# Start-up of the cross-attention kernel: finer loading and splitting of the layer-1 Q and K weights, bank opening, and the order of the first ScalarE copies

A Trainium2 kernel in raw Bass, reviewed for correctness before it was run.

## The reference

~~~python
import numpy as np
import jax
import jax.numpy as jnp
def _softmax(x, axis=-1):
    return jax.nn.softmax(x, axis=axis)
def _gelu(x):
    return jax.nn.gelu(x, approximate=True)
def _silu(x):
    return jax.nn.silu(x)
def _sigmoid(x):
    return jax.nn.sigmoid(x)
def _layernorm(x, axis=-1, eps=1e-05):
    m = jnp.mean(x, axis=axis, keepdims=True)
    v = jnp.var(x, axis=axis, keepdims=True)
    return (x - m) / jnp.sqrt(v + eps)
def _scatter_add(tgt, idx, src, axis=0):
    return tgt.at[idx].add(src)
def _segment_sum(src, seg, n):
    return jax.ops.segment_sum(src, seg, n)
kernel_name = 'mk_xattn_seq_d2_seqx_r2_c2e7a7'
def setup_inputs(seed: int=0):
    np.random.seed(seed)
    _w = jnp.asarray
    def _rec_inputs():
        import jax
        import jax.numpy as jnp
        _rk = jax.random.key(seed)
        x = -0.000125 + 0.9999 * jax.random.normal(jax.random.fold_in(_rk, 1), (16, 256, 2048), jnp.float32)
        _lenS = 256 - jax.random.randint(jax.random.fold_in(_rk, 7), (16,), 0, max(1, 256 // 4) + 1, jnp.int32)
        _lenS2 = 256 - jax.random.randint(jax.random.fold_in(_rk, 8), (16,), 0, max(1, 256 // 4) + 1, jnp.int32)
        _ctx_4096P = jax.random.normal(jax.random.fold_in(_rk, 11), (16, 16, 2048), jnp.float32)
        _ctx_4096c = jax.random.dirichlet(jax.random.fold_in(_rk, 511), 0.3 * jnp.ones((16,), jnp.float32), (16, 256))
        _ctx_4096t = jnp.einsum('bsk,bkd->bsd', _ctx_4096c, _ctx_4096P)
        _ctx_4096t = _ctx_4096t * jax.lax.rsqrt(jnp.mean(jnp.square(_ctx_4096t)) + 1e-12) * 0.953939
        ctx_4096 = -1.52775e-05 + 0.999936 * (_ctx_4096t + 0.3 * jax.random.normal(jax.random.fold_in(_rk, 611), (16, 256, 2048), jnp.float32))
        _validS = jnp.arange(256)[None, :] < _lenS[:, None]
        _validS2 = jnp.arange(256)[None, :] < _lenS2[:, None]
        _causal = jnp.tril(jnp.ones((256, 256), dtype=bool))
        mask_Bx1x4096_ff1 = jnp.where(jnp.ones((16, 1, 2048), dtype=bool), 1.0, 0.0).astype(jnp.float32)
        return (x, ctx_4096, mask_Bx1x4096_ff1)
    x, ctx_4096, mask_Bx1x4096_ff1 = _rec_inputs()
    def _L0_xattn_setup():
        import jax, jax.numpy as jnp
        import numpy as np
        NUM_HEADS = 8
        EPS = 1e-05
        def _conv1x1(W, b, t):
            return jnp.einsum('oc,bcl->bol', W, t) + b[None, :, None]
        key = jax.random.key(seed)
        ks = jax.random.split(key, 12)
        B, C, E, L = (16, 256, 256, 2048)
        s = lambda k, shape, sc=1.0: jax.random.normal(k, shape, dtype=jnp.float32) * sc
        return {'x': s(ks[0], (B, E, L)), 'y': s(ks[1], (B, C, L)), 'Wq': s(ks[2], (E, C), 0.02), 'bq': jnp.zeros((E,), jnp.float32), 'Wk': s(ks[3], (E, C), 0.02), 'bk': jnp.zeros((E,), jnp.float32), 'Wv': s(ks[4], (E, E), 0.02), 'bv': jnp.zeros((E,), jnp.float32), 'Wo': s(ks[5], (E, E), 0.02), 'bo': jnp.zeros((E,), jnp.float32), 'gn_w': jnp.ones((E,), jnp.float32), 'gn_b': jnp.zeros((E,), jnp.float32)}
    _L0_xattn_all = _L0_xattn_setup()
    _L0_xattn_in = {k: v for k, v in _L0_xattn_all.items() if k in ('Wq', 'bq', 'Wk', 'bk', 'Wv', 'bv', 'Wo', 'bo', 'gn_w', 'gn_b')}
    del _L0_xattn_all
    def _L1_xattn_setup():
        import jax, jax.numpy as jnp
        import numpy as np
        NUM_HEADS = 8
        CHUNK = 64
        EPS = 1e-05
        NEG = -1000000000.0
        def _chunk_attn(q, k, v, masks, W_in, b_in, W_out, b_out):
            N, C, T = q.shape
            H, Dh = (NUM_HEADS, C // NUM_HEADS)
            nc = T // CHUNK
            Wq, Wk, Wv = jnp.split(W_in, 3, axis=0)
            bq, bk, bv = jnp.split(b_in, 3, axis=0)
            def proj(t, W, b):
                t = t.transpose(0, 2, 1) @ W.T + b
                return t.reshape(N, nc, CHUNK, H, Dh)
            qh = proj(q, Wq, bq)
            kh = proj(k, Wk, bk)
            vh = proj(v, Wv, bv)
            scale = 1.0 / jnp.sqrt(jnp.asarray(Dh, q.dtype))
            scores = jnp.einsum('bnqhd,bnkhd->bnhqk', qh, kh) * scale
            km = masks[:, 0, :].reshape(N, nc, CHUNK)
            scores = scores + jnp.where(km[:, :, None, None, :] > 0, 0.0, NEG)
            attn = jax.nn.softmax(scores, axis=-1)
            out = jnp.einsum('bnhqk,bnkhd->bnqhd', attn, vh).reshape(N, T, C)
            out = out @ W_out.T + b_out
            out = out.transpose(0, 2, 1) * masks
            return out
        key = jax.random.key(seed)
        ks = jax.random.split(key, 8)
        N, C, T = (4, 256, 2048)
        x = jax.random.normal(ks[0], (N, C, T), dtype=jnp.float32)
        q = jax.random.normal(ks[1], (N, C, T), dtype=jnp.float32)
        k = jax.random.normal(ks[2], (N, C, T), dtype=jnp.float32)
        v = jax.random.normal(ks[3], (N, C, T), dtype=jnp.float32)
        masks = jnp.ones((N, 1, T), dtype=jnp.float32)
        s = 1.0 / np.sqrt(C)
        W_in = jax.random.normal(ks[4], (3 * C, C), dtype=jnp.float32) * s
        b_in = jnp.zeros((3 * C,), dtype=jnp.float32)
        W_out = jax.random.normal(ks[5], (C, C), dtype=jnp.float32) * s
        b_out = jnp.zeros((C,), dtype=jnp.float32)
        return {'x': x, 'q': q, 'k': k, 'v': v, 'masks': masks, 'W_in': W_in, 'b_in': b_in, 'W_out': W_out, 'b_out': b_out}
    _L1_xattn_all = _L1_xattn_setup()
    _L1_xattn_in = {k: v for k, v in _L1_xattn_all.items() if k in ('W_in', 'b_in', 'W_out', 'b_out')}
    del _L1_xattn_all
    return {'x': x, 'ctx_4096': ctx_4096, 'mask_Bx1x4096_ff1': mask_Bx1x4096_ff1, 'L0_xattn_Wq': _L0_xattn_in['Wq'], 'L0_xattn_bq': _L0_xattn_in['bq'], 'L0_xattn_Wk': _L0_xattn_in['Wk'], 'L0_xattn_bk': _L0_xattn_in['bk'], 'L0_xattn_Wv': _L0_xattn_in['Wv'], 'L0_xattn_bv': _L0_xattn_in['bv'], 'L0_xattn_Wo': _L0_xattn_in['Wo'], 'L0_xattn_bo': _L0_xattn_in['bo'], 'L0_xattn_gn_w': _L0_xattn_in['gn_w'], 'L0_xattn_gn_b': _L0_xattn_in['gn_b'], 'L1_xattn_W_in': _L1_xattn_in['W_in'], 'L1_xattn_b_in': _L1_xattn_in['b_in'], 'L1_xattn_W_out': _L1_xattn_in['W_out'], 'L1_xattn_b_out': _L1_xattn_in['b_out']}
def reference(x, ctx_4096, mask_Bx1x4096_ff1, L0_xattn_Wq, L0_xattn_bq, L0_xattn_Wk, L0_xattn_bk, L0_xattn_Wv, L0_xattn_bv, L0_xattn_Wo, L0_xattn_bo, L0_xattn_gn_w, L0_xattn_gn_b, L1_xattn_W_in, L1_xattn_b_in, L1_xattn_W_out, L1_xattn_b_out):
    import jax
    import jax.numpy as jnp
    def _L0_xattn_ref(x, y, Wq, bq, Wk, bk, Wv, bv, Wo, bo, gn_w, gn_b):
        import jax, jax.numpy as jnp
        import numpy as np
        NUM_HEADS = 8
        EPS = 1e-05
        def _conv1x1(W, b, t):
            return jnp.einsum('oc,bcl->bol', W, t) + b[None, :, None]
        B, E, Lx = x.shape
        H = NUM_HEADS
        Dh = E // H
        q = _conv1x1(Wq, bq, y).reshape(B, H, Dh, -1)
        k = _conv1x1(Wk, bk, y).reshape(B, H, Dh, -1)
        v = _conv1x1(Wv, bv, x).reshape(B, H, Dh, Lx)
        scores = jnp.einsum('bhdl,bhel->bhde', q, k) / jnp.sqrt(jnp.float32(E))
        attn = jax.nn.softmax(scores, axis=-1)
        out = jnp.einsum('bhde,bhel->bhdl', attn, v).reshape(B, E, Lx)
        o = _conv1x1(Wo, bo, out) + x
        mu = jnp.mean(o, axis=(1, 2), keepdims=True)
        var = jnp.var(o, axis=(1, 2), keepdims=True)
        o_hat = (o - mu) * jax.lax.rsqrt(var + EPS)
        return o_hat * gn_w[None, :, None] + gn_b[None, :, None]
    def _L1_xattn_ref(x, q, k, v, masks, W_in, b_in, W_out, b_out):
        import jax, jax.numpy as jnp
        import numpy as np
        NUM_HEADS = 8
        CHUNK = 64
        EPS = 1e-05
        NEG = -1000000000.0
        def _chunk_attn(q, k, v, masks, W_in, b_in, W_out, b_out):
            N, C, T = q.shape
            H, Dh = (NUM_HEADS, C // NUM_HEADS)
            nc = T // CHUNK
            Wq, Wk, Wv = jnp.split(W_in, 3, axis=0)
            bq, bk, bv = jnp.split(b_in, 3, axis=0)
            def proj(t, W, b):
                t = t.transpose(0, 2, 1) @ W.T + b
                return t.reshape(N, nc, CHUNK, H, Dh)
            qh = proj(q, Wq, bq)
            kh = proj(k, Wk, bk)
            vh = proj(v, Wv, bv)
            scale = 1.0 / jnp.sqrt(jnp.asarray(Dh, q.dtype))
            scores = jnp.einsum('bnqhd,bnkhd->bnhqk', qh, kh) * scale
            km = masks[:, 0, :].reshape(N, nc, CHUNK)
            scores = scores + jnp.where(km[:, :, None, None, :] > 0, 0.0, NEG)
            attn = jax.nn.softmax(scores, axis=-1)
            out = jnp.einsum('bnhqk,bnkhd->bnqhd', attn, vh).reshape(N, T, C)
            out = out @ W_out.T + b_out
            out = out.transpose(0, 2, 1) * masks
            return out
        out = _chunk_attn(q, k, v, masks, W_in, b_in, W_out, b_out) + x
        mu = jnp.mean(out, axis=2, keepdims=True)
        var = jnp.mean(jnp.square(out - mu), axis=2, keepdims=True)
        return (out - mu) * jax.lax.rsqrt(var + EPS)
    x = _L0_xattn_ref(x, ctx_4096, L0_xattn_Wq, L0_xattn_bq, L0_xattn_Wk, L0_xattn_bk, L0_xattn_Wv, L0_xattn_bv, L0_xattn_Wo, L0_xattn_bo, L0_xattn_gn_w, L0_xattn_gn_b)
    x = _L1_xattn_ref(x, ctx_4096, ctx_4096, ctx_4096, mask_Bx1x4096_ff1, L1_xattn_W_in, L1_xattn_b_in, L1_xattn_W_out, L1_xattn_b_out)
    return x
_drawn_inputs = setup_inputs
def setup_inputs(seed=0):
    import zlib
    import numpy as np
    out = dict(_drawn_inputs(seed))
    spreads = {'L0_xattn_bq': (0.0, 0.1),
     'L0_xattn_bk': (0.0, 0.1),
     'L0_xattn_bv': (0.0, 0.8),
     'L0_xattn_bo': (0.0, 0.8),
     'L0_xattn_gn_w': (1.0, 0.2),
     'L0_xattn_gn_b': (0.0, 0.8),
     'L1_xattn_b_in': (0.0, 0.443),
     'L1_xattn_b_out': (0.0, 0.8)}
    factors = {}
    for name, (base, spread) in spreads.items():
        noise = np.random.default_rng([zlib.crc32(name.encode()), seed]).standard_normal(out[name].shape)
        drawn = base * np.exp(spread * noise) if base else spread * noise
        out[name] = jnp.asarray(drawn.astype(out[name].dtype))
    for name, factor in factors.items():
        out[name] = (out[name] * factor).astype(out[name].dtype)
    return out
~~~

## The kernel before

This version passed the check below.

Parts that the change does not touch are left out, as marked.

~~~python
import concourse.bass as bass
from concourse import mybir
from contextlib import ExitStack
F32 = mybir.dt.float32
F32R = mybir.dt.float32r
BF16 = mybir.dt.bfloat16
ALU = mybir.AluOpType
ACT = mybir.ActivationFunctionType
AX = mybir.AxisListType
P = 128
SAMPLES, E, L = 16, 256, 2048
HEADS, CHUNK, DH = 8, 64, 32
HALVES = E // P
BT = 512
BLOCKS = L // BT
PAIRS = BT // P
SLOTS = BLOCKS * PAIRS
HP = HEADS // 2
QUADS = BLOCKS // 2
EPS = 1e-5
UPPER = ((0, 0), (0, 1), (1, 1))
W_HALF = 2 * HALVES * E
NEG = -1e9
SCALE0 = 1.0 / E ** 0.5
SCALE1 = 1.0 / DH ** 0.5
OFF_HEAD = -3e38
Q_W, K_W, V_W, O_W = range(4)
C_IDENT, C_HEAD, C_RESID, C_MEAN, C_NEG = 0, P, 2 * P, 2 * P + 2 * E, 3 * P + 2 * E
C_ALL = C_NEG + P
V_BQ0, V_BV0, V_BO0, V_GW, V_GB, V_BQ1, V_BK1, V_BV1, V_BO1 = range(9)
S_GRAM = (1, 2, 4, 5)
S_HL, S_HLT, S_SUM, S_T1, S_SC, S_U, S_M, S_X, S_MX = 5, 6, 7, 8, 9, 10, 11, 11, 12
S_TAIL = 12
BEHIND_VALUES = (1, 3)
IN_SAMPLE = {(3, 0): 1}
IN_FIRST = {(0, 0): 4, (0, 1): 4, (1, 0): 4, (1, 1): 4, (2, 0): 4, (2, 1): 4}
X1_ORDER = ((0, 0), (2, 0), (3, 0), (0, 1), (1, 1), (2, 1), (3, 1))
T_Z, T_STORE = 3, (10, 12, 13, 14)
def build(nc, x, ctx, ctx_t, mask, w0, w1, cols, bk0, consts, out):
# ... lines 40 to 44 left out
    with es:
        def sb(name, shape, dt=F32):
            return es.enter_context(nc.sbuf_tensor(name, shape, dt))
        def sem(name):
            return es.enter_context(nc.semaphore(name))
# ... lines 50 to 74 left out
        blocked = sb("blocked", [P, 2, QUADS, P])
        prob = sb("prob", [P, 2, HP, QUADS, HALVES, P])
        prob_t = sb("prob_t", [P, HP, QUADS, HALVES, 2, CHUNK])
        row_max = sb("row_max", [P, 2, 2, 2 * HEADS])
        row_sum = sb("row_sum", [P, 2, 2, 2 * HEADS])
# ... lines 80 to 112 left out
        s_ps = es.enter_context(nc.psum_tensor("s_ps", [P, HP, QUADS, HALVES, 2, CHUNK], F32))
        pt_ps = s_ps[:, :, :, :, :, :].rearrange("p i f g c k -> p i f g (c k)")
        av_ps = s_ps[:, 0:2].rearrange("p c f g e k -> p c (f g e k)").rearrange("p c (g j q) -> p c g j q", g=HALVES, j=PAIRS)
        pj_ps = [es.enter_context(nc.psum_tensor(f"pj_ps{i}", [P, 512], F32)) for i in range(2)]
        l0_ps = [es.enter_context(nc.psum_tensor(f"l0_ps{i}", [P, 512], F32)) for i in range(2)]
        wqk_in, wvo_in, cols_in, consts_in, w0_in = sem("wqk_in"), sem("wvo_in"), sem("cols_in"), sem("consts_in"), sem("w0_in")
        zeros_set, banks_open, mask_set = sem("zeros_set"), sem("banks_open"), sem("mask_set")
        consts_done = sem("consts_done")
        w_hi_done = sem("w_hi_done")
        w_lo_done = sem("w_lo_done")
        c1_ready, head_ones = sem("c1_ready"), sem("head_ones")
        y_in = [sem(f"y_in{i}") for i in range(2)]
# ... lines 125 to 161 left out
                parts = yt_hl[:, :, :, :].rearrange("p l a c -> p (l a c)").rearrange("p (a i t) -> p a i t", a=2, i=HALVES)
                return parts[:, 0], parts[:, 1]
            return att_hi, att_lo
        def x_parts(n, q):
            if n == SAMPLES - 1 and q in (1, 2):
                return y_hi[:, q - 1], y_lo[:, q - 1]
            return x_hi, x_lo
        def over_samples(eng, body):
            for n in range(SAMPLES):
                body(n, n == 0, n == SAMPLES - 1)
        block = es.enter_context(nc.Block())
        @block.sync
        def _(sp):
            def load_y(n, b):
                if exists(n, 4, b - 2):
                    sp.wait_ge(y_hi_done, count(n, 4, b - 2))
                if exists(n, 4, b - 2):
                    sp.wait_ge(y_lo_done, count(n, 4, b - 2))
                sp.dma_start(y_raw[:, b % 2], y_d[n + b // 4][:, :, (b % 4) * BT:(b % 4 + 1) * BT]).then_inc(y_in[b % 2], 16)
            def load_yt(n, q):
                if exists(n, 4, q - 2):
                    sp.wait_ge(yt_hi_done, count(n, 4, q - 2))
                if exists(n, 4, q - 2):
                    sp.wait_ge(yt_lo_done, count(n, 4, q - 2))
                sp.dma_start(yt_raw[:, q % 2], yt_d[n + q // 4][:, (q % 4) * PAIRS:(q % 4 + 1) * PAIRS, :]).then_inc(yt_in[q % 2], 16)
            def load_x(n, q):
                if exists(n, 4, q - 2):
                    sp.wait_ge(x_hi_done, count(n, 4, q - 2))
                if exists(n, 4, q - 2):
                    sp.wait_ge(x_lo_done, count(n, 4, q - 2))
                sp.dma_start(x_raw[:, q % 2], x_d[n + q // 4][:, :, (q % 4) * BT:(q % 4 + 1) * BT]).then_inc(x_in[q % 2], 16)
            def load_mask_b(n, b):
                if exists(n, 8, 2 * (b - 4) + 1):
                    sp.wait_ge(u_done, count(n, 8, 2 * (b - 4) + 1))
                sp.dma_start(mask_b[:, b % 4], mask[n + b // 4][:, (b % 4) * BT:(b % 4 + 1) * BT].to_broadcast([P, BT])).then_inc(mask_b_in[b % 4], 16)
            def store(n, q):
                if n == SAMPLES - 2 and q >= 2:
                    sp.wait_ge(final_act, q - 1)
                elif q == 1:
                    sp.wait_ge(result_act, n + 1)
                else:
                    sp.wait_ge(final_done, count(n, 3, (0, 1, 1, 2)[q]))
                sp.dma_start(out_d[n][:, :, q * BT:(q + 1) * BT], o_sb[:, :, q * BT:(q + 1) * BT]).then_inc(stored[q], 16)
            w_raw = u_sb[:, :, :].rearrange("p h t -> p (h t)")
            load_y(0, 0)
            sp.dma_start(w_raw[:, 0:W_HALF], w1[:, 0:W_HALF]).then_inc(wqk_in, 16)
            sp.dma_start(col[:, :, :], cols).then_inc(cols_in, 16)
            sp.dma_start(w_raw[:, W_HALF:2 * W_HALF], w1[:, W_HALF:2 * W_HALF]).then_inc(wvo_in, 16)
            load_mask_b(0, 0)
            sp.dma_start(cst[:, :], consts).then_inc(consts_in, 16)
            load_y(0, 1)
            load_yt(0, 0)
            load_yt(0, 1)
            sp.dma_start(w0_sb[:, :, :, :], w0).then_inc(w0_in, 16)
            sp.dma_start(bk_row[:, :], bk0.to_broadcast([P, E])).then_inc(w0_in, 16)
            load_mask_b(0, 1)
            load_y(0, 2)
            load_x(0, 0)
            load_x(0, 1)
            def values_done(n, b):
                if exists(n, 4, b):
                    sp.wait_ge(av_ready, count(n, 4, b))
            def body(n, first, last):
                for s in range(SLOTS):
                    b, j = divmod(s, PAIRS)
                    if not first and s in T_STORE:
                        store(n - 1, T_STORE.index(s))
                    if j == 0:
                        if b in BEHIND_VALUES and not (last and b == BLOCKS - 1):
                            values_done(n, b - 1)
                        if s == S_GRAM[2] and not last:
                            load_yt(n, 4)
                        if not (last and b + 3 >= BLOCKS) and b != 3:
                            load_y(n, b + 3)
                        if not (last and b + 2 >= BLOCKS):
                            load_mask_b(n, b + 2)
                    for first_slot, load in ((S_GRAM[0], load_yt), (S_X, load_x)):
                        q = s - first_slot + 2
                        if last and load == load_x:
                            q = {10: 2, 13: 3}.get(s, 0)
                        if 2 <= q < 6 and not (last and q >= 4) and not (load == load_yt and q == 4):
                            load(n, q)
                    if s == SLOTS - 5 and not last:
                        load_y(n, 6)
            over_samples(sp, body)
            def store_half(q, o):
                sp.dma_start(out_d[SAMPLES - 1][:, o, q * BT:(q + 1) * BT], o_sb[:, o, q * BT:(q + 1) * BT]).then_inc(stored[q], 16)
            for q in range(BLOCKS):
                sp.wait_ge(final_act, 2 + q + 1)
                store_half(q, 0)
            done = 3 * (SAMPLES - 1) - 2
# ... lines 253 to 263 left out
        def _(pe):
            mm = nc.tensor.matmul
            def three_pass(dst, parts, halved=0):
                todo = [(lh[a], rh[c]) for lh, rh in parts for a, c in ((0, 0), (0, 1), (1, 0))]
                for i, (lhs, rhs) in enumerate(todo):
                    for cut in (slice(0, 256), slice(256, 512)) if 1 <= i <= halved else (slice(None),):
                        last = mm(dst[:, cut], lhs, rhs[:, cut], start=i == 0, stop=i == len(todo) - 1)
                return last
# ... lines 272 to 275 left out
            def scores(n, b):
                pe.wait_ge(qkv_copied, count(n, 24, 6 * b + 3))
                pe.wait_ge(mask_set, count(n, 8, 2 * b + 1))
                for f in range(QUADS):
                    for g in range(HALVES):
                        for c in range(2):
                            for h in range(2):
                                t = 4 * f + 2 * h + c
                                cut = slice(t * CHUNK, (t + 1) * CHUNK)
                                for i in range(HP):
                                    rows = slice(DH * i, DH * i + DH)
                                    last = mm(s_ps[64 * h:64 * h + 64, i, f, g, c, :], q_s[rows, g, cut], k_s[rows, g, cut],
                                              start=False, stop=True, skip_group_check=True)
# ... lines 289 to 301 left out
            def values(n, b):
                pe.wait_ge(qkv_copied, count(n, 24, 6 * b + 5))
                pe.wait_ge(pt_copied, count(n, 16, 4 * b + 3))
                for j in range(PAIRS):
                    f, h = divmod(j, 2)
                    for g in range(HALVES):
                        for c in range(2):
                            rows = slice(CHUNK * c, CHUNK * c + CHUNK)
                            for i in range(HP):
                                o = g * P + DH * i
                                last = mm(av_ps[DH * i:DH * i + DH, c, g, j, :], v_s[rows, b % 2, j, o:o + DH],
# ... lines 313 to 316 left out
            def qk(n, b, which, g, weights_late=False):
# ... lines 318 to 328 left out
                if weights_late:
                    for i in range(HALVES):
                        mm(pj_ps[bank][:, :], w1_hi[:, which, i, 0:P], y_hi[:, b % 2, i, :], start=i == 0, stop=False)
                        mm(pj_ps[bank][:, :], w1_hi[:, which, i, 0:P], y_lo[:, b % 2, i, :], start=False, stop=False)
                    pe.wait_ge(w_lo_done, 1)
                    for i in range(HALVES):
                        last = mm(pj_ps[bank][:, :], w1_lo[:, which, i, 0:P], y_hi[:, b % 2, i, :], start=False, stop=i == 1)
# ... lines 336 to 339 left out
            def v(n, b, m):
                pe.wait_ge(qkv_copied, count(n, 24, 6 * b + (2 if m == 0 else 4)))
                for t in range(2):
                    cut = slice((2 * m + t) * P, (2 * m + t + 1) * P)
                    last = three_pass(pj_ps[0][:, t * E:(t + 1) * E],
                                      [((y_hi[:, b % 2, i, cut], y_lo[:, b % 2, i, cut]), wpair(V_W, i, 0, E)) for i in range(HALVES)])
# ... lines 346 to 396 left out
                            for h in range(4):
                                o = i * P + DH * h
                                mm(l0_ps[0][DH * h:DH * h + DH, P + i * DH:P + (i + 1) * DH], y_sum_b[:, k, :], w0_sb[:, K_W, k, o:o + DH],
                                   start=k == 0, stop=k == 1)
                    for i in range(HALVES):
                        for k in range(HALVES):
                            for h in range(4):
                                o = i * P + DH * h
                                last = mm(l0_ps[0][DH * h:DH * h + DH, i * DH:(i + 1) * DH], w0_sb[:, Q_W, k, o:o + DH], t1[:, k, o:o + DH],
                                          start=k == 0, stop=k == 1)
                    last.then_inc(sc0_ready, 1)
                elif s == S_U:
                    pe.wait_ge(a0_done, count(n, 1, 0))
                    for i in range(HALVES):
                        last = mm(l0_ps[1][:, i * E:(i + 1) * E], a0_wide[:, i, :], w0_sb[:, O_W, i, :], start=True, stop=True)
                    last.then_inc(u0_ready, 1)
                elif s == S_M:
                    pe.wait_ge(u0_copied, count(n, 1, 0))
                    for k in range(HALVES):
                        for i in range(HALVES):
                            mm(l0_ps[0][:, k * E:(k + 1) * E], w0_sb[:, V_W, i, k * P:(k + 1) * P], u0[:, i, :], start=i == 0, stop=i == 1)
                    for k in range(HALVES):
                        for i in range(HALVES):
                            last = mm(l0_ps[1][:, k:k + 1], u0[:, i, k * P:(k + 1) * P], col[:, V_BV0, i:i + 1], start=i == 0, stop=i == 1)
                    last.then_inc(m_ready, 1)
            def layer0_output(n, q):
                pe.wait_ge(x_hi_done, count(n, 4, q))
                pe.wait_ge(x_lo_done, count(n, 4, q))
                if q == 0:
                    pe.wait_ge(m_lo_done, count(n, 1, 0))
                for o in range(HALVES):
                    if q == 0 and o == 1:
                        pe.wait_ge(o_bias_done, count(n, 1, 0))
                    if exists(n, 8, 2 * q + o - 2):
                        pe.wait_ge(o_copied, count(n, 8, 2 * q + o - 2))
                    three_pass(l0_ps[o][:, :], [((m_hi[:, i, o * P:(o + 1) * P], m_lo[:, i, o * P:(o + 1) * P]), tuple(x[:, i, :] for x in x_parts(n, q)))
                                                for i in range(HALVES)]).then_inc(mx_ready, 1)
            def mean_over_partitions(n):
                pe.wait_ge(o_aggr, count(n, 1, 0))
                mm(l0_ps[0][:, 0:1], mean_mat, o_mv[:, 0:1], start=True, stop=True).then_inc(mean_ready, 1)
            def variance_over_partitions(n):
                pe.wait_ge(dev_done, count(n, 1, 0))
                mm(l0_ps[0][:, 1:2], mean_mat, o_dev[:, 1:2], start=True, stop=True).then_inc(var_ready, 1)
            pe.wait_ge(zeros_set, 1)
            zeros = prob[:, 0, 0].rearrange("p f g m -> p (f g m)")
            for i in range(5):
                last = mm(s_ps[:, i % HP].rearrange("p f g c k -> p (f g c k)"), zeros[:, 0:P], zeros, start=True, stop=True)
            last.then_inc(banks_open, 1)
            pe.wait_ge(w_hi_done, 1)
            qk(0, 0, Q_W, 0, weights_late=True)
            qk(0, 0, Q_W, 1)
            for g in range(2):
                qk(0, 0, K_W, g)
            pe.wait_ge(w_hi_done, 2)
            pe.wait_ge(w_lo_done, 2)
            for m in range(2):
                v(0, 0, m)
            pe.wait_ge(cols_in, 16)
            pe.wait_ge(wvo_in, 16)
            w_raw = u_sb[:, :, :].rearrange("p h t -> p (h t)")[:, 0:2 * W_HALF].rearrange("p (w h o) -> p w h o", w=4, h=HALVES)
            for o in range(HALVES):
                for i in range(HALVES):
                    last = mm(l0_ps[0][:, o:o + 1], w_raw[:, O_W, i, o * P:(o + 1) * P], col[:, V_BV1, i:i + 1], start=i == 0, stop=i == 1)
            last.then_inc(c1_ready, 1)
            scores(0, 0)
            pe.wait_ge(w0_in, 2 * 16)
            def body(n, first, last):
                for s in range(S_TAIL if last else SLOTS):
                    b, j = divmod(s, PAIRS)
                    ahead = not (last and b + 1 >= BLOCKS)
                    behind = not (first and b == 0)
                    if j == 0:
                        if behind:
                            transpose(n, b - 1, 0)
                        if ahead:
                            qk(n, b + 1, Q_W, 0)
                        if behind:
                            transpose(n, b - 1, 1)
                        if s == S_MX:
                            layer0_output(n, 0)
                        if ahead:
                            qk(n, b + 1, Q_W, 1)
                        if s == S_GRAM[2]:
                            gram_part(n, 2)
                        if s == 0 and not first:
                            mean_over_partitions(n - 1)
                        if behind:
                            values(n, b - 1)
                        if s == 0 and not first:
                            variance_over_partitions(n - 1)
                        if s == S_MX:
                            layer0_output(n, 1)
                    elif j == 1:
                        if ahead:
                            qk(n, b + 1, K_W, 0)
                        if s == S_GRAM[0]:
                            gram_part(n, 0)
                        if ahead:
                            qk(n, b + 1, K_W, 1)
                        if s == S_GRAM[3]:
# ... lines 497 to 540 left out
        def _(act):
            copy = nc.scalar.copy
            def split_y(n, b):
                act.wait_ge(y_in[b % 2], count(n, 2, b // 2, 16))
# ... lines 545 to 553 left out
            def split_yt(n, q):
                act.wait_ge(yt_in[q % 2], count(n, 2, q // 2, 16))
                if exists(n, 4, q - 1):
                    act.wait_ge(gram_ready, count(n, 4, q - 1))
                copy(yt_hl[:, :, 0, :], yt_raw[:, q % 2]).then_inc(yt_hi_done, 1)
            def split_x(n, q):
                act.wait_ge(x_in[q % 2], count(n, 2, q // 2, 16))
# ... lines 561 to 564 left out
                elif exists(n, 8, 2 * (q - 1) + 1):
                    act.wait_ge(mx_ready, count(n, 8, 2 * (q - 1) + 1))
                copy(x_parts(n, q)[0][:, :, :], x_raw[:, q % 2]).then_inc(x_hi_done, 1)
            def copy_q(n, b, g):
                act.wait_ge(qkv_ready, count(n, 24, 6 * b + g))
# ... lines 570 to 573 left out
            def copy_k(n, b, g):
                act.wait_ge(qkv_ready, count(n, 24, 6 * b + 2 + g))
                nc.scalar.activation(k_s[:, g, :], pj_ps[g][:, :], ACT.Identity, bias=col[:, V_BK1, g:g + 1]).then_inc(qkv_copied, 1)
            def copy_v(n, b, m):
                act.wait_ge(qkv_ready, count(n, 24, 6 * b + 4 + m))
                if m == 0:
                    if exists(n, 4, b - 2):
                        act.wait_ge(av_ready, count(n, 4, b - 2))
                copy(v_s[:, b % 2, 2 * m:2 * m + 2, :].rearrange("p t o -> p (t o)"), pj_ps[0][:, :]).then_inc(qkv_copied, 1)
            def copy_pt(n, b, e):
                for i in (2 * e, 2 * e + 1):
                    act.wait_ge(transposed, count(n, 16, 4 * b + i))
                    copy(prob_t[:, i].rearrange("p f g h q -> p (f g h q)"), pt_ps[:, i].rearrange("p f g m -> p (f g m)")).then_inc(pt_copied, 1)
            def exponents(n, u):
                act.wait_ge(shifted, count(n, 8, u))
# ... lines 589 to 591 left out
            def preset_mask(n, u):
# ... lines 593 to 602 left out
                for i in (2 * e, 2 * e + 1):
                    last = copy(pt_ps[:, i], blocked[:, b % 2].unsqueeze(2).to_broadcast([P, QUADS, HALVES, P]))
                last.then_inc(mask_set, 1)
            def group_normed(n, q):
# ... lines 607 to 613 left out
            def copy_att(n, b):
                act.wait_ge(av_ready, count(n, 4, b))
                if BLOCKS * n + b == BLOCKS * SAMPLES - 1:
                    act.wait_ge(gram_ready, count(n, 4, 3))
                elif exists(n, 8, 2 * (b - 1) + 1):
                    act.wait_ge(wout_ready, count(n, 8, 2 * (b - 1) + 1))
                for g in range(HALVES):
                    last = copy(att_parts(n, b)[0][:, g, :].rearrange("p (j c q) -> p c j q", j=PAIRS, c=2), av_ps[:, :, g, :, :])
                last.then_inc(att_hi_done, 1)
            def layer0_exponents(n):
                act.wait_ge(a0_shift, count(n, 1, 0))
                for i in range(HALVES):
                    last = nc.scalar.activation(a0[:, i, :], a0[:, i, :], ACT.Exp, bias=a0_max[:, i:i + 1], scale=SCALE0,
                                                accum_out=a0_sum[:, i:i + 1])
                last.then_inc(a0_exp, 1)
            def copy_output(n, q, halves=(0, 1)):
                if exists(n - 1, 1, 0):
                    act.wait_ge(stored[q], count(n - 1, 1, 0, 16))
                if q == 0:
                    act.wait_ge(o_bias_done, count(n, 1, 0))
                for o in halves:
                    act.wait_ge(mx_ready, count(n, 8, 2 * q + o))
                    nc.scalar.activation(o_sb[:, o, q * BT:(q + 1) * BT], l0_ps[o][:, :], ACT.Identity,
                                         bias=o_bias[:, o:o + 1]).then_inc(o_copied, 1)
            def result(q, o):
                cut = o_sb[:, o, q * BT:(q + 1) * BT]
                return nc.scalar.activation(cut, cut, ACT.Identity, scale=z_rstd[:, o:o + 1], bias=z_neg_shift[:, o:o + 1])
            def normed_half(n, q, o):
                act.wait_ge(o_stats_done, count(n, 8, 2 * q + o))
                cut = o_sb[:, o, q * BT:(q + 1) * BT]
                nc.scalar.activation(cut, cut, ACT.Identity, scale=gn[:, 0, o:o + 1], bias=gn[:, 1, o:o + 1]).then_inc(x1_tail, 1)
            def copy_hl(n):
                act.wait_ge(gram_ready, count(n, 4, 3))
                for i in range(HALVES):
                    last = copy(hl[:, i, :], l0_ps[i][:, E:2 * E])
                last.then_inc(hl_copied, 1)
            def copy_lower(n):
                act.wait_ge(lower_ready, count(n, 1, 0))
                copy(gram[:, 1, 0:P], l0_ps[0][:, E:E + P]).then_inc(gram_done, 1)
            def copy_u0(n):
                act.wait_ge(u0_ready, count(n, 1, 0))
                copy(u0[:, :, :], l0_ps[1][:, :].rearrange("p (i o) -> p i o", i=HALVES)).then_inc(u0_copied, 1)
            w_raw = u_sb[:, :, :].rearrange("p h t -> p (h t)")
            w_hi = w1_hi[:, :, :, :].rearrange("p w h o -> p (w h o)")
            split_y(0, 0)
            act.wait_ge(wqk_in, 16)
            copy(w_hi[:, 0:W_HALF], w_raw[:, 0:W_HALF]).then_inc(w_hi_done, 1)
            act.wait_ge(wvo_in, 16)
            copy(w_hi[:, W_HALF:2 * W_HALF], w_raw[:, W_HALF:2 * W_HALF]).then_inc(w_hi_done, 1)
            act.wait_ge(cols_in, 16)
            for g in range(2):
                copy_q(0, 0, g)
            split_y(0, 1)
            for g in range(2):
                copy_k(0, 0, g)
            preset_mask(0, 0)
            preset_mask(0, 1)
            for m in range(2):
                copy_v(0, 0, m)
            split_yt(0, 0)
            act.wait_ge(w0_in, 2 * 16)
            for h in range(4):
                rows = slice(DH * h, DH * h + DH)
                last = nc.scalar.mul(bk_l[rows, :, :], bk_row[rows, :].rearrange("p (i o) -> p i o", i=HALVES)[:, :, rows], float(L))
            last.then_inc(consts_done, 1)
            def body(n, first, last):
                for s in range(S_TAIL if last else SLOTS):
                    b, j = divmod(s, PAIRS)
                    ahead = not (last and b + 1 >= BLOCKS)
                    behind = not (first and b == 0)
                    if j == 0:
                        if behind:
                            copy_pt(n, b - 1, 0)
                        if ahead:
                            copy_q(n, b + 1, 0)
                        if behind:
                            copy_pt(n, b - 1, 1)
                        if s == S_MX:
                            copy_output(n, 0)
                            split_x(n, 1)
                        if ahead:
                            copy_q(n, b + 1, 1)
                        if behind:
                            exponents(n, 2 * b + 1)
                        else:
                            exponents(0, 0)
                        if s == S_GRAM[3] - 1:
                            split_yt(n, 3)
                        if ahead and behind:
                            preset_mask(n, 2 * (b + 1) + 1)
                        if not first and s == 4:
                            group_normed(n - 1, 1)
                    elif j == 1:
                        if behind:
                            copy_att(n, b - 1)
                        if s == S_MX + 1:
                            copy_output(n, 1)
                        if s == S_MX + 1:
                            split_x(n, 2)
                        if ahead:
                            copy_k(n, b + 1, 0)
                        if not behind:
                            exponents(0, 1)
                            preset_mask(0, 3)
# ... lines 718 to 726 left out
                    elif j == 2:
                        if s == S_SC + 1:
                            layer0_exponents(n)
                        if ahead:
                            copy_v(n, b + 1, 0)
                        if s == S_X - 1:
                            split_x(n, 0)
# ... lines 734 to 749 left out
                        if ahead:
                            copy_v(n, b + 1, 1)
                        if not first and s == S_U:
                            act.wait_ge(z_norm_done, n)
# ... lines 754 to 794 left out
        def _(dve):
# ... lines 796 to 806 left out
            def flags(n, b):
# ... lines 808 to 810 left out
                for h in range(2):
                    rows = slice(64 * h, 64 * h + 64)
                    last = nc.vector.tensor_scalar(blocked[rows, b % 2], mask_b[rows, b % 4, :].rearrange("p (f h m) -> p f h m", f=QUADS, h=2)[:, :, h, :],
                                                   0.0, NEG / SCALE1, ALU.is_le, ALU.mult)
# ... lines 815 to 916 left out
                dve.wait_ge(var_ready, count(n, 1, 0))
                nc.vector.tensor_scalar(o_var[:, :], l0_ps[0][:, 1:2], EPS, None, ALU.add).then_inc(gn_step, 1)
            def stats_of_z(n, q):
                dve.wait_ge(z_done, count(n, 4, q))
                for o in range(HALVES):
                    nc.vector.bn_stats(z_stats[:, o, q, :], o_sb[:, o, q * BT:(q + 1) * BT]).then_inc(z_stats_done, 1)
            def join_half(n, q, o):
                if (q, o) == (1, 0):
                    dve.wait_ge(x1_own, 1)
                else:
                    dve.wait_ge(x1_tail, X1_ORDER.index((q, o)) + 1)
                dve.wait_ge(u_done, count(n, 8, 2 * q + o))
                cut = slice(q * BT, (q + 1) * BT)
                tt(o_sb[:, o, cut], o_sb[:, o, cut], u_sb[:, o, cut], ALU.add).then_inc(z_tail, 1)
            def stats_of_half(n, q, o):
                nc.vector.bn_stats(z_stats[:, o, q, :], o_sb[:, o, q * BT:(q + 1) * BT]).then_inc(z_stats_done, 1)
            def stats_half(n, q, o, k):
                dve.wait_ge(z_tail, k)
                stats_of_half(n, q, o)
            def norm_half(n, o):
                dve.wait_ge(z_stats_done, 8 * n + 4 * (o + 1))
                nc.vector.tensor_copy(carrier[:, 0:1], ident[:, 0:1])
                nc.vector.bn_aggr(z_mv[:, o, :], z_stats[:, o, :, :].rearrange("p a b -> p (a b)")).then_inc(z_step, 1)
                dve.wait_ge(z_step, n + o + 1)
                nc.vector.tensor_scalar(z_var[:, o:o + 1], z_mv[:, o, 1:2], EPS, None, ALU.add).then_inc(z_norm_step, 1)
                nc.vector.tensor_scalar(z_neg_mean[:, o:o + 1], z_mv[:, o, 0:1], -1.0, None, ALU.mult).then_inc(z_neg_step, 1)
            def instance_norm(n):
                dve.wait_ge(z_stats_done, count(n, 8, 7))
                nc.vector.tensor_copy(carrier[:, 0:1], ident[:, 0:1])
                for o in range(HALVES):
                    last = nc.vector.bn_aggr(z_mv[:, o, :], z_stats[:, o, :, :].rearrange("p a b -> p (a b)"))
                last.then_inc(z_step, 1)
                dve.wait_ge(z_step, count(n, 1, 0))
                nc.vector.tensor_scalar(z_var[:, :], z_mv[:, :, 1], EPS, None, ALU.add).then_inc(z_norm_step, 1)
                nc.vector.tensor_scalar(z_neg_mean[:, :], z_mv[:, :, 0], -1.0, None, ALU.mult).then_inc(z_neg_step, 1)
            def result(n, q):
                if q == 0:
                    dve.wait_ge(z_norm_done, n + 1)
                for o in range(HALVES):
                    cut = o_sb[:, o, q * BT:(q + 1) * BT]
                    last = nc.vector.tensor_scalar(cut, cut, z_rstd[:, o:o + 1], z_neg_shift[:, o:o + 1], ALU.mult, ALU.add)
                last.then_inc(final_done, 1)
            w_raw = u_sb[:, :, :].rearrange("p h t -> p (h t)")
            w_hi, w_lo = w1_hi[:, :, :, :].rearrange("p w h o -> p (w h o)"), w1_lo[:, :, :, :].rearrange("p w h o -> p (w h o)")
            split_y(0, 0)
            for i in range(2):
                cut = slice(i * W_HALF, (i + 1) * W_HALF)
                dve.wait_ge(w_hi_done, i + 1)
                tt(w_lo[:, cut], w_raw[:, cut], w_hi[:, cut], ALU.subtract).then_inc(w_lo_done, 1)
            flags(0, 0)
            split_y(0, 1)
            split_yt(0, 0)
            dve.wait_ge(consts_in, 16)
            nc.vector.tensor_scalar(head_mask, head_mask, 0.0, None, ALU.is_ge).then_inc(head_ones, 1)
            dve.wait_ge(head_ones, 1)
            dve.wait_ge(c1_ready, 1)
            tt(c1[:, :], l0_ps[0][:, 0:HALVES], col[:, V_BO1, :], ALU.add).then_inc(c1_done, 1)
            dve.wait_ge(c1_done, 1)
            dve.wait_ge(consts_done, 1)
            for e in range(2):
                top(0, e)
                shift(0, e)
            def body(n, first, last):
                for s in range(S_TAIL if last else SLOTS):
                    b, j = divmod(s, PAIRS)
                    ahead = not (last and b + 1 >= BLOCKS)
                    behind = not (first and b == 0)
                    if j == 0:
                        if not (first and b < 2):
                            branch(n, b - 2, 1)
                        if s == 0 and not first:
                            group_mean(n - 1)
                            split_yt(n, 0)
                        if s == S_GRAM[2]:
                            split_yt(n, 2)
                        if ahead:
                            flags(n, b + 1)
                        sums(n, 2 * b)
                        if s == 0 and not first:
                            group_deviation(n - 1)
                        if s == S_MX:
                            stats_of_o(n, 0)
                            split_x(n, 1)
                        if not first and s == S_T1:
                            stats_of_z(n - 1, 2)
                            stats_of_z(n - 1, 3)
                        if s == 0 and not first:
                            group_variance(n - 1)
                        if s == S_T1:
                            layer0(n, s)
                        if s == S_MX and not first:
                            result(n - 1, 2)
# ... lines 1009 to 1110 left out
        def _(pool):
# ... lines 1112 to 1126 left out
            def join(n, q):
                pool.wait_ge(x1_done, count(n, 4, q))
                pool.wait_ge(u_done, count(n, 8, 2 * q + 1))
                cut = slice(q * BT, (q + 1) * BT)
                nc.gpsimd.tensor_tensor(o_sb[:, :, cut], o_sb[:, :, cut], u_sb[:, :, cut], ALU.add).then_inc(z_done, 1)
            def instance_norm(n):
# ... lines 1133 to 1137 left out
            def instance_norm_half(n, o):
                cut = slice(o, o + 1)
                pool.wait_ge(z_norm_step, n + o + 1)
                nc.gpsimd.tensor_tensor(z_rstd[:, cut], z_var[:, cut], power[:, cut], ALU.pow).then_inc(z_rstd_done, 1)
# ... lines 1142 to 1169 left out
def kernel(x, ctx_4096, mask_Bx1x4096_ff1, L0_xattn_Wq, L0_xattn_bq, L0_xattn_Wk, L0_xattn_bk, L0_xattn_Wv, L0_xattn_bv,
# ... lines 1171 to 1179 left out
    w0 = np.stack([halves(np.asarray(L0_xattn_Wq).T), halves(np.asarray(L0_xattn_Wk).T), halves(L0_xattn_Wv),
                   halves(np.asarray(L0_xattn_Wo).T)], axis=1)
    w1 = np.zeros((P, HALVES * L), np.float32)
    w1[:, :4 * HALVES * E] = np.stack([halves(w_in[:E].T), halves(w_in[E:2 * E].T), halves(w_in[2 * E:].T),
                                       halves(np.asarray(L1_xattn_W_out).T)], axis=1).reshape(P, -1)
    cols = np.stack([halves(v)[:, :, 0] for v in (L0_xattn_bq, L0_xattn_bv, L0_xattn_bo, L0_xattn_gn_w, L0_xattn_gn_b,
# ... lines 1186 to 1198 left out
    given = {
        "x": np.asarray(x), "ctx": np.asarray(ctx_4096), "ctx_t": np.asarray(ctx_4096).transpose(0, 2, 1),
        "mask": np.asarray(mask_Bx1x4096_ff1), "w0": w0, "w1": w1, "cols": cols,
        "bk0": np.asarray(L0_xattn_bk).reshape(1, E), "consts": consts,
    }
    nc = bacc.Bacc("TRN2", target_bir_lowering=False, num_devices=1, dynamic_dma_scratch_size=1024)
    arrays, args = {}, {}
    for name, a in given.items():
        arrays[f"in_{name}"] = np.ascontiguousarray(a)
        args[name] = nc.dram_tensor(f"in_{name}", a.shape, mybir.dt.float32, kind="ExternalInput").ap()
    args["out"] = nc.dram_tensor("out_z", (SAMPLES, E, L), mybir.dt.float32, kind="ExternalOutput").ap()
# ... lines 1210 to 1212 left out
~~~

## The change

The change shortens the lead-in before the first projection. The Q and K weights of layer 1 now arrive in two DMAs, and ScalarE and VectorE split each matrix into its high and low parts as it lands, so TensorE can begin Q while K is still on its way. A repeated bank-opening matmul is dropped. The first V copy moves ahead of the second mask preset, so that TensorE gets `pj_ps[0]` back earlier.

~~~diff
--- before.py
+++ after.py
@@ -203,9 +203,10 @@
                     sp.wait_ge(final_done, count(n, 3, (0, 1, 1, 2)[q]))
                 sp.dma_start(out_d[n][:, :, q * BT:(q + 1) * BT], o_sb[:, :, q * BT:(q + 1) * BT]).then_inc(stored[q], 16)
             w_raw = u_sb[:, :, :].rearrange("p h t -> p (h t)")
             load_y(0, 0)
-            sp.dma_start(w_raw[:, 0:W_HALF], w1[:, 0:W_HALF]).then_inc(wqk_in, 16)
+            for i in range(2):
+                sp.dma_start(w_raw[:, i * W_HALF // 2:(i + 1) * W_HALF // 2], w1[:, i * W_HALF // 2:(i + 1) * W_HALF // 2]).then_inc(wqk_in, 16)
             sp.dma_start(col[:, :, :], cols).then_inc(cols_in, 16)
             sp.dma_start(w_raw[:, W_HALF:2 * W_HALF], w1[:, W_HALF:2 * W_HALF]).then_inc(wvo_in, 16)
             load_mask_b(0, 0)
             sp.dma_start(cst[:, :], consts).then_inc(consts_in, 16)
@@ -438,18 +439,20 @@
                 pe.wait_ge(dev_done, count(n, 1, 0))
                 mm(l0_ps[0][:, 1:2], mean_mat, o_dev[:, 1:2], start=True, stop=True).then_inc(var_ready, 1)
             pe.wait_ge(zeros_set, 1)
             zeros = prob[:, 0, 0].rearrange("p f g m -> p (f g m)")
-            for i in range(5):
+            for i in range(HP):
                 last = mm(s_ps[:, i % HP].rearrange("p f g c k -> p (f g c k)"), zeros[:, 0:P], zeros, start=True, stop=True)
             last.then_inc(banks_open, 1)
             pe.wait_ge(w_hi_done, 1)
             qk(0, 0, Q_W, 0, weights_late=True)
             qk(0, 0, Q_W, 1)
+            pe.wait_ge(w_hi_done, 2)
+            pe.wait_ge(w_lo_done, 2)
             for g in range(2):
                 qk(0, 0, K_W, g)
-            pe.wait_ge(w_hi_done, 2)
-            pe.wait_ge(w_lo_done, 2)
+            pe.wait_ge(w_hi_done, 3)
+            pe.wait_ge(w_lo_done, 3)
             for m in range(2):
                 v(0, 0, m)
             pe.wait_ge(cols_in, 16)
             pe.wait_ge(wvo_in, 16)
@@ -655,10 +658,12 @@
                 copy(u0[:, :, :], l0_ps[1][:, :].rearrange("p (i o) -> p i o", i=HALVES)).then_inc(u0_copied, 1)
             w_raw = u_sb[:, :, :].rearrange("p h t -> p (h t)")
             w_hi = w1_hi[:, :, :, :].rearrange("p w h o -> p (w h o)")
             split_y(0, 0)
-            act.wait_ge(wqk_in, 16)
-            copy(w_hi[:, 0:W_HALF], w_raw[:, 0:W_HALF]).then_inc(w_hi_done, 1)
+            for i in range(2):
+                act.wait_ge(wqk_in, 16 * (i + 1))
+                cut = slice(i * W_HALF // 2, (i + 1) * W_HALF // 2)
+                copy(w_hi[:, cut], w_raw[:, cut]).then_inc(w_hi_done, 1)
             act.wait_ge(wvo_in, 16)
             copy(w_hi[:, W_HALF:2 * W_HALF], w_raw[:, W_HALF:2 * W_HALF]).then_inc(w_hi_done, 1)
             act.wait_ge(cols_in, 16)
             for g in range(2):
@@ -666,11 +671,11 @@
             split_y(0, 1)
             for g in range(2):
                 copy_k(0, 0, g)
             preset_mask(0, 0)
+            copy_v(0, 0, 0)
             preset_mask(0, 1)
-            for m in range(2):
-                copy_v(0, 0, m)
+            copy_v(0, 0, 1)
             split_yt(0, 0)
             act.wait_ge(w0_in, 2 * 16)
             for h in range(4):
                 rows = slice(DH * h, DH * h + DH)
@@ -958,10 +963,9 @@
                 last.then_inc(final_done, 1)
             w_raw = u_sb[:, :, :].rearrange("p h t -> p (h t)")
             w_hi, w_lo = w1_hi[:, :, :, :].rearrange("p w h o -> p (w h o)"), w1_lo[:, :, :, :].rearrange("p w h o -> p (w h o)")
             split_y(0, 0)
-            for i in range(2):
-                cut = slice(i * W_HALF, (i + 1) * W_HALF)
+            for i, cut in enumerate((slice(0, W_HALF // 2), slice(W_HALF // 2, W_HALF), slice(W_HALF, 2 * W_HALF))):
                 dve.wait_ge(w_hi_done, i + 1)
                 tt(w_lo[:, cut], w_raw[:, cut], w_hi[:, cut], ALU.subtract).then_inc(w_lo_done, 1)
             flags(0, 0)
             split_y(0, 1)
~~~

## The check

The check is the build for the chip, then a run in the instruction-level simulator with its race detector on. The run must end, and the outputs must be finite and agree with the reference within bounds. The ways it can end:

A. it passes
B. a data race: two accesses to the same memory (SBUF, PSUM or DRAM) that nothing orders, a PSUM bank conflict among them
C. a semaphore race: a wait that different increments can meet, or an increment or clear that is not ordered with a wait and can change what the wait sees
D. deadlock or hang: instructions wait on each other for ever, whether the build finds the cycle, the simulator stops, or the run times out
E. NaN or inf turns up in an output or on the way
F. wrong values: finite, but they differ from the reference by more than the check allows
G. a read of memory that was never written or still holds another tile's data, or an access out of bounds
H. the build refuses the kernel: no space, an operand or instruction that the hardware rules do not allow, or a check of the builder such as low-precision accumulation
I. the chip stops the program with an error

## The review, before the run

**Slices.** `W_HALF = 2 * HALVES * E` is 1024, so `W_HALF // 2` is 512, exactly one weight matrix of `HALVES * E`. The cuts are Q = [0,512), K = [512,1024) and V with O = [1024,2048). SP, ACT and DVE use the same cuts, with no gap or overlap.

**`w_hi_done` and `w_lo_done`.** ACT now increments `w_hi_done` three times, in the order Q, K, VO. DVE waits for `i + 1` and increments `w_lo_done` three times in the same order. PE waits for 1 before Q, with the low part covered by the `w_lo_done` wait of 1 inside `weights_late`. It waits for 2 and 2 before K, and 3 and 3 before `v`. Each semaphore has one producing engine working in order, so these thresholds are sound.

**Bank opening.** `s_ps` holds 4·2·2·2·64 = 2048 fp32 per partition, which is four banks. `range(HP)` opens each bank once. The removed fifth matmul only repeated bank 0, so `scores` with `start=False` still finds its bits set.

**ACT reorder.** `copy_v(0, 0, 0)` waits for the fifth `qkv_ready`. `v(0, 0, 0)` needs `qkv_copied` at 3 (Q0, Q1, K0) and both weight semaphores at 3. None of these depends on `preset_mask(0, 1)`. The increments of `qkv_copied` keep their order Q0, Q1, K0, K1, V0, V1. `v(0, 0, 1)` needs 5, which V0 supplies. `scores(0, 0)` still waits for `mask_set` at 2. There is no cycle.

**Reuse of `u_sb` as `w_raw`.** DVE reads each slice itself after ACT's copy of it. PE's read of the O weights is covered by `c1_ready`, which DVE waits for before the main body. The change does not disturb this order.

**`wqk_in`: the place that deserves the least trust.** SP issues both halves back to back in `for i in range(2)`, each ending in `.then_inc(wqk_in, 16)`. No wait separates them, so both are in flight on one semaphore.

ACT then runs `act.wait_ge(wqk_in, 16 * (i + 1))`. The second wait, for 32, needs every increment of both transfers and is sound. The first wait, for 16, is meant to say that the Q half has landed, but nothing ties those sixteen counts to the first DMA.

The Trainium skill's page "DMA: Bandwidth & Descriptors" says that a transfer's up to 16 engines finish independently, each posting its own +1. It also says that two DMAs in flight on one semaphore can satisfy the earlier wait with the later one's counts. Both transfers here span 128 partitions, so k = 16. Fourteen counts from the Q half and two from the K half already make 16. ACT would then copy `w_raw[:, 0:512]` while two engines still have Q rows to land. Sharing the SP queue does not order their completions.

The surrounding code avoids this pattern. `y_in`, `yt_in` and `x_in` have one semaphore per slot, and each reload waits for the consumers of the earlier load. `w0_in` is shared by two DMAs, but its visible waits are for the full `2 * 16`. `wqk_in` and `wvo_in` are separate semaphores. The old `wqk_in` had a single DMA and a single wait for 16.

A race detector that tracks which increments can meet a wait should object to the wait for 16. The same fault could instead be named as an unordered DMA write and ACT read of `w_raw`. If the detector treats one queue as completing in order, the run passes, because the values would then be right. One semaphore per half would close the hole.

**Numerics and build.** The arithmetic is unchanged. The operands are narrower slices of the same tensors, and no new memory is used.

Chances: A 13%, B 6%, C 76%, D 1%, E 1%, F 1%, G 1%, H 1%, I 0%.

Forecast: C

## The result

The version failed with a semaphore race.

~~~text
SemaphoreRace: Activation (I-18283) waits for semaphore $100 wqk_in >= 16, which can be met by SP (I-53) (incremented it to 16) and also by SP (I-54) (incremented it to 32): on hardware the wait may pass after either.
~~~

## The repair

A later version passed the same check. Against the failing version:

~~~diff
--- before.py
+++ after.py
@@ -109,19 +109,20 @@
         z_var = sb("z_var", [P, HALVES])
         z_rstd = sb("z_rstd", [P, HALVES])
         z_neg_mean = sb("z_neg_mean", [P, HALVES])
         z_neg_shift = sb("z_neg_shift", [P, HALVES])
         s_ps = es.enter_context(nc.psum_tensor("s_ps", [P, HP, QUADS, HALVES, 2, CHUNK], F32))
         pt_ps = s_ps[:, :, :, :, :, :].rearrange("p i f g c k -> p i f g (c k)")
         av_ps = s_ps[:, 0:2].rearrange("p c f g e k -> p c (f g e k)").rearrange("p c (g j q) -> p c g j q", g=HALVES, j=PAIRS)
         pj_ps = [es.enter_context(nc.psum_tensor(f"pj_ps{i}", [P, 512], F32)) for i in range(2)]
         l0_ps = [es.enter_context(nc.psum_tensor(f"l0_ps{i}", [P, 512], F32)) for i in range(2)]
-        wqk_in, wvo_in, cols_in, consts_in, w0_in = sem("wqk_in"), sem("wvo_in"), sem("cols_in"), sem("consts_in"), sem("w0_in")
+        wqk_in = [sem("wq_in"), sem("wk_in")]
+        wvo_in, cols_in, consts_in, w0_in = sem("wvo_in"), sem("cols_in"), sem("consts_in"), sem("w0_in")
         zeros_set, banks_open, mask_set = sem("zeros_set"), sem("banks_open"), sem("mask_set")
         consts_done = sem("consts_done")
         w_hi_done = sem("w_hi_done")
         w_lo_done = sem("w_lo_done")
         c1_ready, head_ones = sem("c1_ready"), sem("head_ones")
         y_in = [sem(f"y_in{i}") for i in range(2)]
         yt_in = [sem(f"yt_in{i}") for i in range(2)]
         x_in = [sem(f"x_in{i}") for i in range(2)]
         mask_b_in = [sem(f"mask_b_in{i}") for i in range(BLOCKS)]
@@ -199,19 +200,19 @@
                     sp.wait_ge(final_act, q - 1)
                 elif q == 1:
                     sp.wait_ge(result_act, n + 1)
                 else:
                     sp.wait_ge(final_done, count(n, 3, (0, 1, 1, 2)[q]))
                 sp.dma_start(out_d[n][:, :, q * BT:(q + 1) * BT], o_sb[:, :, q * BT:(q + 1) * BT]).then_inc(stored[q], 16)
             w_raw = u_sb[:, :, :].rearrange("p h t -> p (h t)")
             load_y(0, 0)
             for i in range(2):
-                sp.dma_start(w_raw[:, i * W_HALF // 2:(i + 1) * W_HALF // 2], w1[:, i * W_HALF // 2:(i + 1) * W_HALF // 2]).then_inc(wqk_in, 16)
+                sp.dma_start(w_raw[:, i * W_HALF // 2:(i + 1) * W_HALF // 2], w1[:, i * W_HALF // 2:(i + 1) * W_HALF // 2]).then_inc(wqk_in[i], 16)
             sp.dma_start(col[:, :, :], cols).then_inc(cols_in, 16)
             sp.dma_start(w_raw[:, W_HALF:2 * W_HALF], w1[:, W_HALF:2 * W_HALF]).then_inc(wvo_in, 16)
             load_mask_b(0, 0)
             sp.dma_start(cst[:, :], consts).then_inc(consts_in, 16)
             load_y(0, 1)
             load_yt(0, 0)
             load_yt(0, 1)
             sp.dma_start(w0_sb[:, :, :, :], w0).then_inc(w0_in, 16)
             sp.dma_start(bk_row[:, :], bk0.to_broadcast([P, E])).then_inc(w0_in, 16)
@@ -654,19 +655,19 @@
                 act.wait_ge(lower_ready, count(n, 1, 0))
                 copy(gram[:, 1, 0:P], l0_ps[0][:, E:E + P]).then_inc(gram_done, 1)
             def copy_u0(n):
                 act.wait_ge(u0_ready, count(n, 1, 0))
                 copy(u0[:, :, :], l0_ps[1][:, :].rearrange("p (i o) -> p i o", i=HALVES)).then_inc(u0_copied, 1)
             w_raw = u_sb[:, :, :].rearrange("p h t -> p (h t)")
             w_hi = w1_hi[:, :, :, :].rearrange("p w h o -> p (w h o)")
             split_y(0, 0)
             for i in range(2):
-                act.wait_ge(wqk_in, 16 * (i + 1))
+                act.wait_ge(wqk_in[i], 16)
                 cut = slice(i * W_HALF // 2, (i + 1) * W_HALF // 2)
                 copy(w_hi[:, cut], w_raw[:, cut]).then_inc(w_hi_done, 1)
             act.wait_ge(wvo_in, 16)
             copy(w_hi[:, W_HALF:2 * W_HALF], w_raw[:, W_HALF:2 * W_HALF]).then_inc(w_hi_done, 1)
             act.wait_ge(cols_in, 16)
             for g in range(2):
                 copy_q(0, 0, g)
             split_y(0, 1)
             for g in range(2):
~~~

## Why

The fault lies in two places that meet on one semaphore. SP issues two transfers with nothing between them:

`for i in range(2):` … `.then_inc(wqk_in, 16)`

ACT then waits once for each half:

`act.wait_ge(wqk_in, 16 * (i + 1))`

In trip i = 0 ACT waits for 16 and copies `w_raw[:, 0:512]`, the Q weights. In trip i = 1 it waits for 32 and copies `w_raw[:, 512:1024]`, the K weights.

These two DMAs are the only increments of `wqk_in`, so its final value is 32. The wait for 32 needs all of both transfers and is sound. The wait for 16 needs only half of the total, and nothing says which half. SP does not wait for the Q transfer before it issues the K transfer, so both are in flight together.

The tool's message matches this. The ACT wait for 16 is the one of trip i = 0. The SP instruction that took the semaphore to 16 is the Q transfer, and the one that took it to 32 is the K transfer. In the order the simulator took, Q came first. The detector still objects, because the K transfer's increment could also meet the wait. ACT could then read Q rows that have not landed.

VectorE inherits the weakness. Its subtract over the same Q slice waits only for ACT's `w_hi_done`, so nothing else orders it behind the Q transfer.

Before the change the same semaphore had one DMA and one wait for 16. Those 16 counts were all there were, so the wait could mean only one thing. Splitting the transfer without splitting the semaphore broke that.

Every changed line of the repair serves the one cure:

- `wqk_in = [sem("wq_in"), sem("wk_in")]` makes one semaphore per half, and the line after it declares the other four as before.
- `.then_inc(wqk_in[i], 16)` gives each transfer its own semaphore.
- `act.wait_ge(wqk_in[i], 16)` waits for the full count of exactly the transfer whose bytes are copied next.

Each wait can now be met by one DMA only. This is a real cure, not a silenced check: the wait now implies that its own half has landed, whichever transfer finishes first.

The rest of the change stands untouched in the version that passed. That covers the three-step `w_hi_done` and `w_lo_done`, the bank opening over `range(HP)`, and the earlier `copy_v(0, 0, 0)`. None of it took part in the failure.

Two other fixes would close the hole with one semaphore: ACT could wait for 32 before its first copy, or SP could wait for the first transfer before issuing the second. Each gives up some of the overlap the split was for. Both are not run.

The evidence does not show stale data being read. The message reports a wait that two increments can meet, and says nothing of values.

## On a chip

Yes, it could do harm: ACT could split Q weights of which some rows had not yet arrived, and the first Q projection could then be wrong with no error raised. This rests on the Trainium skill's page "DMA: Bandwidth & Descriptors", which reports stale partitions observed on trn2 when two in-flight DMAs shared a semaphore. No chip run of this kernel is shown.

## The review in hindsight

The review named the fault, the line and the letter. The deciding step was to ask of each wait whether its value needs every increment that may be in flight. It found that "The second wait, for 32, needs every increment of both transfers and is sound", and that for the first "nothing ties those sixteen counts to the first DMA".

Comparing with the code around it supported this: one semaphore per slot for `y_in`, `yt_in` and `x_in`, and only full-total waits in sight on the shared `w0_in`. The remedy it proposed, one semaphore per half, is the one that passed.

Its clearance of the other edits also held, since they remain in the passing version. One small gap is that it did not follow the weak wait into VectorE's subtract, which reads the same Q slice with no order of its own behind the transfer.

## What to carry to other kernels

When one DMA is cut into several that are in flight together, and a wait is for one part alone, cut its semaphore too. While several transfers are in flight on one semaphore, check that each wait needs their full total; a wait for a part of it names no particular transfer. Issue order on one queue does not order completions, so give each in-flight transfer its own semaphore, or wait for one before issuing the next, or let every wait need their full total.
